# A change to a kernel

A Trainium2 kernel in raw Bass. Each change is traced through the code before it is run; then its result is given, and at the end why.

## The inputs

From the reference program:

~~~python
kernel_name = 'mk_decoder_preln_d4_seqx_r8_60c2d7'
~~~

The reference program's inputs, by name, type and shape:

~~~text
x: float32 [8, 256, 128]
ctx_1024: float32 [8, 64, 128]
mask_SxS2_bk1: bool [256, 64]
mask_BxS2_bk0: bool [8, 64]
mask_BxS2_bf1: bool [8, 64]
L0_attn_wq: float32 [128, 128]
L0_attn_wk: float32 [128, 128]
L0_attn_wv: float32 [128, 128]
L0_attn_wo: float32 [128, 128]
L0_attn_pope_bias: float32 [16, 8]
L0_xattn_W_q: float32 [128, 128]
L0_xattn_b_q: float32 [128]
L0_xattn_W_k: float32 [128, 128]
L0_xattn_b_k: float32 [128]
L0_xattn_W_v: float32 [128, 128]
L0_xattn_b_v: float32 [128]
L0_ffn_ln_g: float32 [128]
L0_ffn_ln_b: float32 [128]
L0_ffn_router_w: float32 [128, 8]
L0_ffn_up_W: float32 [8, 128, 512]
L0_ffn_up_b: float32 [8, 512]
L0_ffn_down_W: float32 [8, 512, 128]
L0_ffn_down_b: float32 [8, 128]
L0_ffn_spec0_W: float32 [2, 512, 512]
L0_ffn_spec0_b: float32 [2, 512]
L0_ffn_ln0_g: float32 [2, 512]
L0_ffn_ln0_b: float32 [2, 512]
L0_ffn_spec1a_W: float32 [2, 512, 256]
L0_ffn_spec1a_b: float32 [2, 256]
L0_ffn_spec1b_W: float32 [2, 256, 512]
L0_ffn_spec1b_b: float32 [2, 512]
L0_ffn_ln1_g: float32 [2, 512]
L0_ffn_ln1_b: float32 [2, 512]
L0_ffn_spec2_W: float32 [2, 512, 512]
L0_ffn_spec2_b: float32 [2, 512]
L1_attn_A_log: float32 [128, 16]
L1_attn_B_p: float32 [128, 16]
L1_attn_C_p: float32 [128, 16]
L1_attn_D_p: float32 [128]
L1_attn_W_dt: float32 [128, 128]
L1_attn_b_dt: float32 [128]
L1_xattn_q_w: float32 [128, 128]
L1_xattn_q_b: float32 [128]
L1_xattn_kv_w: float32 [256, 128]
L1_xattn_kv_b: float32 [256]
L1_xattn_proj_w: float32 [128, 128]
L1_xattn_proj_b: float32 [128]
L1_ffn_w_gate: float32 [512, 128]
L1_ffn_w_up: float32 [512, 128]
L1_ffn_w_down: float32 [128, 512]
L2_attn_Wq: float32 [1024, 128]
L2_attn_Wk: float32 [256, 128]
L2_attn_Wv: float32 [256, 128]
L2_attn_Wo: float32 [128, 1024]
L2_attn_Wkc: float32 [16, 64]
L2_attn_Wg_slc: float32 [16, 128]
L2_attn_Wg_swa: float32 [16, 128]
L2_xattn_Wq: float32 [128, 128]
L2_xattn_bq: float32 [128]
L2_xattn_Wk: float32 [128, 128]
L2_xattn_bk: float32 [128]
L2_xattn_Wv: float32 [128, 128]
L2_xattn_bv: float32 [128]
L2_xattn_Wo: float32 [128, 128]
L2_xattn_bo: float32 [128]
L2_xattn_w1: float32 [64, 3]
L2_xattn_b1: float32 [64]
L2_xattn_w2: float32 [64, 64]
L2_xattn_b2: float32 [64]
L2_xattn_w3: float32 [1, 64]
L2_xattn_b3: float32 [1]
L2_ffn_Wg: float32 [128, 1]
L2_ffn_Wq: float32 [128, 128]
L2_ffn_Wk: float32 [128, 128]
L2_ffn_Wv: float32 [128, 128]
L2_ffn_Wo: float32 [128, 128]
L3_attn_wq: float32 [128, 128]
L3_attn_wk: float32 [128, 32]
L3_attn_wv: float32 [128, 32]
L3_attn_wo: float32 [128, 128]
L3_xattn_g1: float32 [128]
L3_xattn_b1: float32 [128]
L3_xattn_g2: float32 [128]
L3_xattn_b2: float32 [128]
L3_xattn_Wq: float32 [128, 1024]
L3_xattn_Wkv: float32 [128, 2048]
L3_xattn_Wo: float32 [1024, 128]
L3_xattn_bo: float32 [128]
L3_ffn_Wr: float32 [128, 8]
L3_ffn_W1: float32 [8, 128, 512]
L3_ffn_W2: float32 [8, 512, 128]
~~~

## The kernel

This version passes the check below. Parts that the changes do not touch are left out, as marked.

~~~python
from contextlib import ExitStack
from itertools import zip_longest
import numpy as np
import concourse.bass as bass
from concourse import mybir
F32 = mybir.dt.float32
BF16 = mybir.dt.bfloat16
U8 = mybir.dt.uint8
U32 = mybir.dt.uint32
I32 = mybir.dt.int32
ALU = mybir.AluOpType
ACT = mybir.ActivationFunctionType
AX = mybir.AxisListType
B, S, D, SC = 8, 256, 128, 64
QT = S // 128
NT = B * QT
H = 16
# ... lines 18 to 20 left out
class Weights:
    def __init__(self, nc, name, dram, at):
        self.nc, self.dram, self.at = nc, dram, at
        self.stack = ExitStack()
        self.sb = self.stack.enter_context(nc.sbuf_tensor(f"{name}_weights", [128, dram.shape[1]], F32))
        self.loaded = nc.alloc_semaphore(f"{name}_weights_loaded")
# ... lines 27 to 35 left out
class Stage:
    def __init__(self, nc, name):
        self.nc, self.name = nc, name
        self.stack = ExitStack()
        self.sems = []
    def sb(self, name, shape, dt=F32):
        return self.stack.enter_context(self.nc.sbuf_tensor(f"{self.name}_{name}", shape, dt))
    def ps(self, name, shape=(128, 512), dt=F32):
        return self.stack.enter_context(self.nc.psum_tensor(f"{self.name}_{name}", list(shape), dt))
    def sem(self, name):
        s = self.nc.alloc_semaphore(f"{self.name}_{name}")
        self.sems.append(s)
        return s
# ... lines 49 to 52 left out
class Ring:
    def __init__(self, st, name, banks, uses):
        self.banks = [st.ps(f"{name}{i}") for i in range(banks)]
        self.filled = [st.sem(f"{name}{i}_filled") for i in range(banks)]
        self.freed = [st.sem(f"{name}{i}_freed") for i in range(banks)]
        self.n = banks
        self.per = [(uses - i + banks - 1) // banks for i in range(banks)]
    def bank(self, k):
        return self.banks[k % self.n]
    def full(self, k):
        return self.filled[k % self.n]
    def free(self, k):
        return self.freed[k % self.n]
# ... lines 66 to 68 left out
    def wait_free(self, eng, b, k):
        eng.wait_ge(self.free(k), b * self.per[k % self.n] + k // self.n + 1)
    def wait_filled(self, eng, b, k):
        eng.wait_ge(self.full(k), b * self.per[k % self.n] + k // self.n + 1)
    def wait_emptied(self, eng, b, k):
        eng.wait_ge(self.free(k), b * self.per[k % self.n] + k // self.n + 2)
# ... lines 75 to 80 left out
class Lane:
    def __init__(self, st, lane=0, lanes=1, tag=None):
        tag = f"lane{lane}_" if tag is None else tag
        self.nc, self.lane, self.lanes = st.nc, lane, lanes
        self.sb = lambda name, *a: st.sb(tag + name, *a)
        self.ps = lambda name, *a: st.ps(tag + name, *a)
        self.sem = lambda name: st.sem(tag + name)
# ... lines 88 to 95 left out
class Norm:
    def __init__(self, st, x, of=None):
        self.x, self.nc, self.of = x, st.nc, of
        self.batch = st.batch if isinstance(st, Lane) else lambda i: i
        if of:
            st = Lane(st, tag="again_")
        self.stats = st.sb("stats", [128, QT, 6])
        self.mv = st.sb("mv", [128, QT, 2])
        self.veps = st.sb("veps", [128, QT])
        self.rstd = st.sb("rstd", [128, QT])
        self.neghalf = st.sb("neghalf", [128, QT])
        self.xn = st.sb("xn", [128, QT, D])
        self.mv_done = st.sem("mv_done")
        self.veps_done = st.sem("veps_done")
        self.rstd_done = st.sem("rstd_done")
        self.xn_done = st.sem("xn_done")
        self.half_set = st.sem("half_set")
# ... lines 113 to 117 left out
    def take_moments(self, eng, i):
# ... lines 119 to 123 left out
        for t in range(QT):
            eng.bn_aggr(self.mv[:, t, :], self.stats[:, t, :]).then_inc(self.mv_done, 1)
# ... lines 126 to 140 left out
class SelfLane:
    LAG, PR = 2, 3
    SR = 2
    def __init__(self, st, lane, lanes, g, w, ktab, spec):
        self.g, self.w, self.ktab, self.spec = g, w, ktab, spec
        self.d, self.NG, self.causal = spec["d"], spec["groups"], spec["causal"]
        self.nq, self.nk, self.kreps = spec["qchunks"], spec["kchunks"], spec["heads_of_kchunk"]
        self.gates, self.rope = spec["gates"], spec["rope"]
        self.NP = H // 2
        self.NI = self.NP * QT
# ... lines 151 to 155 left out
        self.CH = self.nq + self.nk
# ... lines 157 to 162 left out
        self.share = self.nk * self.kreps == H
        self.act_tile = 1 if self.causal else 0
        st = Lane(st, lane, lanes)
        self.batch = st.batch
        self.R = Ring(st, "r", self.SR, self.SCORES + self.NI)
        self.T = Ring(st, "t", 2, self.OUT + 1)
        self.nrm = Norm(st, g["x"])
        self.xnT = st.sb("xnT", [128, S])
# ... lines 171 to 177 stand in the diff
        self.OT = st.sb("ot", [128, 1 if self.dense else self.NG, S])
        self.nmax = st.sb("nmax", [128, self.PR, 2])
        self.sums = st.sb("sums", [128, self.PR, 2])
        self.rec = st.sb("rec", [128, self.PR, 2])
        self.weight = st.sb("weight", [128, self.PR, 2])
        self.gate = st.sb("gate", [128, QT, 2, H])
        self.gsum = st.sb("gsum", [128, QT, H])
        self.parts, self.joined = st.sem("parts"), st.sem("joined")
        self.soft_abs, self.soft_exp, self.soft_ln = st.sem("soft_abs"), st.sem("soft_exp"), st.sem("soft_ln")
        self.soft_sum = st.sem("soft_sum")
        self.kbd_pool, self.kbd_vector, self.v_set = st.sem("kbd_pool"), st.sem("kbd_vector"), st.sem("v_set")
        self.kbd_scalar = st.sem("kbd_scalar")
# ... lines 190 to 211 left out
    def pool_start(self, pool, b):
        yield
        for k in range(1, self.CH + 1):
            if self.rope:
# ... lines 216 to 222 stand in the diff
        if not self.rope:
            yield
            for c in range(self.nk):
                self.lone_keys(pool, b, c)
            yield
    def pool_items(self, pool, b, first, end):
        for s in range(first, end):
            i = s - 1
            if 0 <= i < self.NI:
# ... lines 232 to 235 left out
                pool.tensor_tensor(P[:, :, 0:n], P[:, :, 0:n],
                                   by[:, i % self.PR, :].unsqueeze(2).to_broadcast([128, 2, n]),
# ... lines 238 to 240 left out
            yield
    def lone_keys(self, pool, b, c):
# ... lines 243 to 249 stand in the diff
                               self.w("kmask")[:, j:j + 2].unsqueeze(2).to_broadcast([128, 2, S]),
                               ALU.mult).then_inc(self.kbd_pool, 1)
    def lone_keys_vector(self, v, b, c):
        kreps = self.kreps
        v.wait_ge(self.joined, b * self.CH + self.nq + c + 1)
        for j in range(kreps):
            h = c * kreps + j
            if h // 2 % 3 == 0:
                one = v.tensor_scalar(self.kbd[:, h, :], self.k_sb[:, c, :], self.w("kmask")[:, j:j + 1], None, ALU.mult)
                if h % 2:
                    one.then_inc(self.kbd_vector, 1)
    def lone_keys_scalar(self, act, b, c):
        kreps = self.kreps
        act.wait_ge(self.joined, b * self.CH + self.nq + c + 1)
        for j in range(kreps):
            h = c * kreps + j
            if h // 2 % 3 == 1:
                one = act.activation(self.kbd[:, h, :], self.k_sb[:, c, :], ACT.Identity, scale=self.w("kmask")[:, j:j + 1])
                if h % 2:
                    one.then_inc(self.kbd_scalar, 1)
    def tensor_start(self, pe, b):
        R, w, g, nv, xnT = self.R, self.w, self.g, self.nv, self.xnT
# ... lines 272 to 305 left out
    def tensor_items(self, pe, b, first, end):
        R, T, g, w, NI, LAG = self.R, self.T, self.g, self.w, self.NI, self.LAG
        for i in range(first, end):
            if i == 0:
                pe.wait_ge(self.joined, b * self.CH + self.nq)
            if i < NI:
                u, qt = divmod(i, QT)
                n = self.keys_of(qt)
                kh = self.khead(2 * u)
                if self.share:
# ... lines 316 to 327 stand in the diff
                                   start=False, stop=True)
                mm.then_inc(R.full(k), 1)
# ... lines 330 to 355 left out
    def products(self, pe, b, gr):
        T, MW, k = self.T, self.MW, self.group_use(gr)
# ... lines 358 to 360 left out
        for u in range(gr * self.per_group, (gr + 1) * self.per_group):
            for hh in range(2):
                h = 2 * u + hh
                j = h % (128 // MW)
                row = MW * gr if self.dense else MW * j
# ... lines 366 to 373 left out
    def pt_copy(self, copy, eng, b, j):
        T = self.T
        u, qt = divmod(j, QT)
# ... lines 377 to 389 left out
    def soft_exponential(self, act, b, k):
        a = self.tmp[:, k - 1, 0, :]
        act.wait_ge(self.soft_abs, b * self.CH + k)
        act.activation(a, a, ACT.Exp, scale=-1.0).then_inc(self.soft_exp, 1)
    def scalar_start(self, act, b):
        R, CH = self.R, self.CH
        R.wait_filled(act, b, 0)
        act.activation(self.xnT[:, :], R.bank(0)[:, 0:S], ACT.Copy).then_inc(R.free(0), 1)
        yield
        for k in range(1, CH + 1):
            if not self.rope:
                R.wait_filled(act, b, k)
                act.activation(self.tmp[:, k - 1, 0, :], R.bank(k)[:, 0:S], ACT.Abs).then_inc(self.soft_abs, 1)
                if k > 1:
                    self.soft_exponential(act, b, k - 1)
            yield
        if self.gates:
            R.wait_filled(act, b, self.G_USE)
            act.activation(self.gate[:, :, :, :], R.bank(self.G_USE)[:, 0:QT * 2 * H]
                           .rearrange("p (t g h) -> p t g h", t=QT, g=2), ACT.Exp, scale=-1.0)\
                .then_inc(R.free(self.G_USE), 1)
        if self.rope and self.share:
            for c in range(self.nk):
                self.lone_keys_scalar(act, b, c)
        yield
        if not self.rope:
            self.soft_exponential(act, b, CH)
            yield
            act.wait_ge(self.soft_exp, b * CH + CH)
# ... lines 419 to 424 left out
    def scalar_items(self, act, b, first, end):
        R, T, NI, LAG = self.R, self.T, self.NI, self.LAG
# ... lines 427 to 446 left out
    def vector_start(self, v, b):
        R, CH, w = self.R, self.CH, self.w
        SCALE = self.d ** -0.5
        yield
        for k in range(1, CH + 1):
            R.wait_filled(v, b, k)
            if self.rope:
                part = self.tmp[:, (k - 1) % 2, :, :]
                scale = SCALE if k <= self.nq else 1.0
                if k > 2:
                    v.wait_ge(self.joined, b * CH + k - 2)
# ... lines 458 to 460 left out
                v.wait_ge(self.parts, b * CH + k)
                v.sem_inc(R.free(k), 1)
            else:
                v.wait_ge(self.soft_abs, b * CH + k)
# ... lines 465 to 509 left out
    def vector_items(self, v, b, first, end):
        R, T, NI, LAG, x = self.R, self.T, self.NI, self.LAG, self.g["x"]
        for i in range(first, end):
# ... lines 513 to 523 left out
            if 0 <= j < NI:
# ... lines 525 to 527 left out
                if self.gates:
                    u, qt = divmod(j, QT)
# ... lines 530 to 547 left out
    NI = H // 2 * QT
# ... lines 549 to 556 left out
def self_attention(nc, g, name, wts, spec):
    LANES = 2
    nk, rope = spec["kchunks"], spec["rope"]
    st = Stage(nc, name)
# ... lines 561 to 565 left out
    lanes = [SelfLane(st, n, LANES, g, w, ktab, spec) for n in range(LANES)]
    with nc.Block(f"{name}_block") as block:
# ... lines 568 to 584 left out
        def _(act):
            if not rope:
                act.wait_ge(tables, 1)
                act.activation(phase[:, 1, :], phase[:, 0, :], ACT.Sin).then_inc(tables, 1)
                act.activation(phase[:, 2, :], phase[:, 0, :], ACT.Sin, scale=0.5).then_inc(tables, 1)
            batches(act, [(ln.scalar_start, ln.scalar_items, ln.STEPS) for ln in lanes])
        @block.vector
        def _(v):
            v.wait_ge(loaded, 16)
            if not rope:
# ... lines 595 to 612 left out
                v.wait_ge(tables, 3 + nk)
# ... lines 614 to 620 left out
class CrossLane:
    HI = 8
# ... lines 623 to 631 stand in the diff
        self.T = Ring(st, "t", 2, 4 if self.stats else self.I0 + NI + 3)
        self.scores = [st.ps(f"s{i}") for i in range(self.SR)]
        self.nrm = Norm(st, g["x"])
        self.xnT = st.sb("xnT", [128, S])
        self.q_sb = st.sb("q", [128, S])
        self.kbd = st.sb("kbd", [128, H, SC])
        self.ctx2 = st.sb("ctx2", [128, 2, SC])
        self.vbd = st.sb("vbd", [128, 2 * (128 + 16)])
        self.P = st.sb("p", [128, NI, HI, SC])
        self.sq = st.sb("sq", [128, NI, HI, SC]) if self.stats else None
        self.PT = st.sb("pt", [128, H // 2, S])
        self.OT = st.sb("ot", [128, S])
        self.over = st.sb("over", [128, S])
        self.top = st.sb("top", [128, NI, HI])
# ... lines 646 to 651 stand in the diff
        self.s_filled, self.top_done, self.sub_done = st.sem("s_filled"), st.sem("top_done"), st.sem("sub_done")
        self.kmask_done = st.sem("kmask_done")
        self.exp_done, self.sum_done, self.rec_done = st.sem("exp_done"), st.sem("sum_done"), st.sem("rec_done")
        self.p_done, self.sq_done, self.rows_done = st.sem("p_done"), st.sem("sq_done"), st.sem("rows_done")
        self.added = st.sem("added")
    def sync_setup(self, sp):
        self.T.credit(sp)
        sp.sem_inc(self.sub_done, self.SR)
# ... lines 660 to 668 left out
    def pool(self, pool, b):
        HI, NI, P = self.HI, self.NI, self.P
        pool.wait_ge(self.kmask_done, b + 1)
        self.lone_keys(pool, b, 1).then_inc(self.kbd_pool, 1)
# ... lines 673 to 684 left out
    def tensor(self, pe, b):
        HI, NI, T, w, g = self.HI, self.NI, self.T, self.w, self.g
# ... lines 687 to 690 left out
        mm.then_inc(T.full(self.XT), 1)
        yield
# ... lines 693 to 702 stand in the diff
            if i == 0:
                T.wait_emptied(pe, b, self.Q)
            if i < NI:
                t, hh = divmod(i, 2)
                if i < 2:
                    pe.wait_ge(self.kbd_pool if i else self.kbd_vector, b + 1)
                pe.wait_ge(self.sub_done, b * NI + i + 1)
                bank = self.scores[i % self.SR]
                mm = pe.matmul(bank[:, :], self.q_sb[:, t * 128:t * 128 + 128],
                               self.kbd[:, hh * HI:hh * HI + HI, :], start=True, stop=(self.mode != "plain"))
                if self.mode == "plain":
                    mm = pe.matmul(bank[:, :].rearrange("p (h k) -> p h k", h=HI), g["onesb"][:, :],
# ... lines 715 to 720 stand in the diff
                T.wait_free(pe, b, self.I0 + i)
                for m in range(4):
                    mm = pe.transpose(T.bank(self.I0 + i)[:, m * 128:m * 128 + 128],
                                      self.P[:, i, 2 * m:2 * m + 2, :], g["ident"][:, :])
# ... lines 725 to 731 stand in the diff
            for f in range(3):
                for t in range(QT):
                    mm = pe.matmul(T.bank(k)[0:64, 0:H], self.w1s[:, f * 64:f * 64 + 64],
                                   self.row[:, f, 2 * t:2 * t + 2, :], start=(n == 0), stop=(n == 3 * QT - 1))
# ... lines 736 to 738 left out
        else:
            k = self.I0 + NI
            pe.wait_ge(self.v_half, 2 * b + 2)
            T.wait_emptied(pe, b, k - 2)
            T.wait_emptied(pe, b, k - 1)
            for n, left in enumerate((self.vbd, w("ones"))):
                T.wait_free(pe, b, k + n)
                for m in range(4):
                    for gr in range(2):
                        at = (128 * gr + 32 * m) if n == 0 else 32 * gr
                        mm = pe.matmul(T.bank(k + n)[32 * m:32 * m + 32, 0:S], left[:, at:at + 32],
                                       self.PT[:, 4 * gr + m, :], start=(gr == 0), stop=(gr == 1),
                                       tile_position=(0, 32 * m))
# ... lines 752 to 761 left out
    def scalar(self, act, b):
        NI, T = self.NI, self.T
        T.wait_filled(act, b, self.XT)
        act.activation(self.xnT[:, :], T.bank(self.XT)[:, 0:S], ACT.Copy).then_inc(T.free(self.XT), 1)
        yield
        T.wait_filled(act, b, self.Q)
        act.activation(self.q_sb[:, :], T.bank(self.Q)[:, 0:S], ACT.Identity, scale=self.SCALE[self.mode],
# ... lines 769 to 774 stand in the diff
                act.activation(self.sq[:, i, :, :], self.P[:, i, :, :], ACT.Square, bias=self.g["minus_mean"][:, :])\
                    .then_inc(self.sq_done, 1)
            i = s - 2
            if 0 <= i < NI and not self.stats:
                t, hh = divmod(i, 2)
                T.wait_filled(act, b, self.I0 + i)
                act.activation(self.PT[:, 4 * hh:4 * hh + 4, t * 128:t * 128 + 128],
# ... lines 782 to 787 left out
            yield
    def vector(self, v, b):
# ... lines 790 to 814 stand in the diff
            if i < NI:
                v.wait_ge(self.s_filled, b * NI + i + 1)
# ... lines 817 to 824 stand in the diff
                src = self.row[:, 1, i, :] if self.stats else self.top[:, i, :]
                v.wait_ge(self.top_done, b * NI + i + 1)
                v.tensor_tensor(P[:, i, :, :], sv, src.unsqueeze(2).to_broadcast([128, HI, SC]),
                                ALU.subtract).then_inc(self.sub_done, 1)
            i = s - 2
            if 0 <= i < NI and self.stats:
                v.wait_ge(self.exp_done, b * NI + i + 1)
                v.tensor_reduce(self.sums[:, i, :], P[:, i, :, :], AX.X, ALU.add).then_inc(self.sum_done, 1)
                v.wait_ge(self.sum_done, b * NI + i + 1)
                v.reciprocal(self.rec[:, i, :], self.sums[:, i, :]).then_inc(self.rec_done, 1)
# ... lines 835 to 841 stand in the diff
                self.nrm.norm_rows(v, b + 1)
            yield
        if self.stats:
            k = self.I0
            T.wait_filled(v, b, k)
            v.tensor_copy(g["hidden"][:, c, :], T.bank(k)[0:64, 0:H]).then_inc(T.free(k), 1)
            yield
        else:
# ... lines 850 to 861 left out
            v.tensor_tensor(x[:, bass.ds(QT * c, QT), :], x[:, bass.ds(QT * c, QT), :],
                            w("ob").unsqueeze(1).to_broadcast([128, QT, D]), ALU.add).then_inc(self.added, 1)
            yield
    SCALE = {"plain": (D // H) ** -0.5, "stats": (D // H) ** -0.5, "tempered": 1.0}
def cross_attention(nc, g, name, wts, mode):
    LANES = 2
    SCALE = CrossLane.SCALE[mode]
    st = Stage(nc, name)
    w, loaded = wts.of, wts.loaded
    kT = st.sb("kT", [128, B, SC])
    qbias = st.sb("qbias", [128, 1])
# ... lines 873 to 879 stand in the diff
        def _(sp):
# ... lines 881 to 892 left out
        def _(pe):
            pe.wait_ge(loaded, 16)
            pe.matmul(kps[:, :], w("k"), g["ctxT"][:, :, :], start=True, stop=True).then_inc(kT_filled, 1)
# ... lines 896 to 901 left out
        def _(act):
            act.wait_ge(loaded, 16)
            act.activation(qbias[:, :], w("qb"), ACT.Copy, scale=SCALE).then_inc(set_up, 1)
# ... lines 905 to 911 left out
        def _(v):
            v.wait_ge(loaded, 16)
            if mode == "stats":
                for f, n in enumerate((SC * S, S, (SC - 1) * S)):
                    v.tensor_scalar(w1s[:, f * 64:f * 64 + 64], w("w1")[:, f * 64:f * 64 + 64], 1.0 / n, None,
# ... lines 917 to 919 left out
                ln.nrm.take_moments(v, 0)
# ... lines 921 to 926 stand in the diff
def temperature(nc, g, wts):
    st = Stage(nc, "temp")
    loaded = wts.loaded
    ps = st.ps("ps")
    N = B * H
# ... lines 932 to 938 left out
    def w(key, rows=64):
        return wts.of(key)[0:rows, :]
    with nc.Block("temp_block") as block:
        @block.scalar
        def _(act):
# ... lines 944 to 949 left out
            act.activation(lt[:, :], lt[:, :], ACT.Exp, scale=-1.0).then_inc(clipped, 1)
# ... lines 951 to 975 left out
class L0_xattn_lane:
    XT, Q, V, SCORES, PTURNED, OUT = 0, 1, 2, 3, 4, 5
    def __init__(self, st, lane, lanes, g, w, kT, qbias, keep, fill):
        self.g, self.w, self.kT, self.qbias, self.keep, self.fill = g, w, kT, qbias, keep, fill
        st = Lane(st, lane, lanes)
        self.batch = st.batch
        self.T = Ring(st, "t", 2, self.OUT + QT)
        self.nrm = Norm(st, g["x"])
        self.xnT = st.sb("xnT", [128, S])
        self.q_sb = st.sb("q", [128, S])
        self.ctx1 = st.sb("ctx1", [128, 2, SC])
        self.v_sb = st.sb("v", [2 * SC, D])
        self.P = st.sb("p", [128, QT, SC])
        self.P2 = st.sb("p2", [128, QT, SC])
        self.PT = st.sb("pt", [QT * SC, 128])
        self.top = st.sb("top", [128, QT])
        self.sums = st.sb("sums", [128, QT])
        self.rec = st.sb("rec", [128, QT])
        self.ctx1_done, self.masked, self.top_done = st.sem("ctx1_done"), st.sem("masked"), st.sem("top_done")
        self.less_top, self.exp_done, self.sum_done = st.sem("less_top"), st.sem("exp_done"), st.sem("sum_done")
        self.rec_done, self.p_done = st.sem("rec_done"), st.sem("p_done")
# ... lines 997 to 1000 left out
        T, w = self.T, self.w
# ... lines 1002 to 1035 left out
        T = self.T
# ... lines 1037 to 1052 left out
        T, w, P, x, c = self.T, self.w, self.P, self.g["x"], self.batch(b)
        v.tensor_copy(self.ctx1[:, :, :], self.g["ctxT"][:, c, :].unsqueeze(1).to_broadcast([128, 2, SC]))\
# ... lines 1055 to 1088 left out
def L0_xattn(nc, g, wts):
    LANES = 4
    st = Stage(nc, "l0x")
    w, loaded = wts.of, wts.loaded
    qbias = st.sb("qbias", [128, 1])
    kT = st.sb("kT", [128, B, SC])
# ... lines 1095 to 1099 left out
    lanes = [L0_xattn_lane(st, n, LANES, g, w, kT, qbias, keep, fill) for n in range(LANES)]
# ... lines 1101 to 1145 left out
class L1_ffn_lane:
# ... lines 1147 to 1149 left out
    def __init__(self, st, lane, lanes, g, wq, wmean):
        self.g, self.wq, self.wmean = g, wq, wmean
        F, FC = self.F, self.FC
        st = Lane(st, lane, lanes)
        self.batch = st.batch
        self.nrm = Norm(st, g["x"])
        self.amax = st.sb("amax", [128, QT])
        self.ascale = st.sb("ascale", [128, QT])
        self.xr = st.sb("xr", [128, QT, D])
        self.xr2 = st.sb("xr2", [128, QT, D])
        self.xq = st.sb("xq", [128, QT, D], BF16)
        self.xqT = st.sb("xqT", [128, S], BF16)
        self.back = st.sb("back", [128, QT, 3])
        self.gate = st.sb("gate", [128, QT, F])
        self.h = st.sb("h", [128, QT, F])
        self.hr = st.sb("hr", [128, QT, F])
        self.hq = st.sb("hq", [128, QT, F], BF16)
        self.hqT = st.sb("hqT", [128, QT, FC, 128], BF16)
        self.hmax = st.sb("hmax", [128, QT])
        self.hscale = st.sb("hscale", [128, QT])
        self.tps = st.ps("tps", (128, 1024), BF16)
        self.gps, self.ups, self.yps = st.ps("gps"), st.ps("ups"), st.ps("yps")
        self.xstep, self.xq_done = st.sem("xstep"), st.sem("xq_done")
        self.xT_filled, self.xT_done = st.sem("xT_filled"), st.sem("xT_done")
        self.g_filled, self.u_filled = st.sem("g_filled"), st.sem("u_filled")
        self.gate_done, self.h_done = st.sem("gate_done"), st.sem("h_done")
        self.hstep, self.hq_done = st.sem("hstep"), st.sem("hq_done")
        self.hT_filled, self.hT_done = st.sem("hT_filled"), st.sem("hT_done")
        self.y_filled, self.y_done = st.sem("y_filled"), st.sem("y_done")
# ... lines 1179 to 1183 left out
        for bank, n, sem in ((self.gps, 0, self.g_filled), (self.ups, 1, self.u_filled)):
# ... lines 1185 to 1299 left out
    LANES = 2
    F = L1_ffn_lane.F
    st = Stage(nc, "l1f")
# ... lines 1303 to 1310 left out
    lanes = [L1_ffn_lane(st, n, LANES, g, wq, wmean) for n in range(LANES)]
# ... lines 1312 to 1366 left out
    LANES = 4
# ... lines 1368 to 1370 left out
    st = Stage(nc, "l1a")
# ... lines 1372 to 1384 left out
    lanes = [Lane(st, n, LANES) for n in range(LANES)]
# ... lines 1386 to 1483 left out
            v.tensor_tensor(BA[:, :], BA[:, :], w("B"), ALU.mult).then_inc(aset, 1)
# ... lines 1485 to 1488 left out
            v.tensor_scalar(diag_D[:, :], ident[:, :], w("D"), None, ALU.mult).then_inc(cols_done, 1)
# ... lines 1490 to 1558 left out
class L2_ffn_lane:
    C, HI = S // 2, 4
    NI = H // HI
    SR = 2
    XT, GATE, PICK, QK, V, SELT, ITEM = 0, 1, 2, 3, 4, 5, 6
    AV, SUM, PROJ, BACK = ITEM + NI, ITEM + NI + 1, ITEM + NI + 2, ITEM + NI + 3
    GS = 5
    def __init__(self, st, lane, lanes, g, w):
        self.g, self.w = g, w
        C, NI, HI = self.C, self.NI, self.HI
        st = Lane(st, lane, lanes)
        self.batch = st.batch
        self.T = Ring(st, "t", 2, self.BACK + 1)
        self.scores = [st.ps(f"s{i}") for i in range(self.SR)]
        self.nrm = Norm(st, g["x"])
        self.xnT = st.sb("xnT", [128, S])
        self.gates = st.sb("gates", [128, S])
        self.junk = st.sb("junk", [128, 3 * QT, S])
        self.own = st.sb("own", [128, QT])
        self.above = st.sb("above", [128, QT])
        self.equal = st.sb("equal", [128, QT])
        self.rank = st.sb("rank", [128, QT])
        self.sel = st.sb("sel", [128, QT, C])
        self.selT = st.sb("selT", [C, S])
        self.picked = st.sb("picked", [128, C])
        self.q_sb = st.sb("q", [128, C])
        self.k_sb = st.sb("k", [128, C])
        self.kbd = st.sb("kbd", [128, H, C])
        self.v_sb = st.sb("v", [C, 4, 160])
        self.P = st.sb("p", [128, NI, HI, C])
        self.PT = st.sb("pt", [C, NI, HI, C])
        self.OT = st.sb("ot", [128, C])
        self.o_sb = st.sb("o_sb", [C, D])
        self.top = st.sb("top", [128, NI, HI])
        self.over = st.sb("over", [128, C])
        self.v_set, self.gstep, self.sel_done = st.sem("v_set"), st.sem("gstep"), st.sem("sel_done")
        self.kbd_vector, self.kbd_pool = st.sem("kbd_vector"), st.sem("kbd_pool")
        self.s_filled, self.top_done = st.sem("s_filled"), st.sem("top_done")
        self.sub_done, self.exp_done = st.sem("sub_done"), st.sem("exp_done")
# ... lines 1598 to 1602 left out
        T, C, HI, NI = self.T, self.C, self.HI, self.NI
# ... lines 1604 to 1613 left out
    def tensor(self, pe, b):
        T, C, HI, NI, w, ident, sel = self.T, self.C, self.HI, self.NI, self.w, self.g["ident"], self.sel
        XT, GATE, PICK, QK, V, SELT, ITEM = self.XT, self.GATE, self.PICK, self.QK, self.V, self.SELT, self.ITEM
# ... lines 1617 to 1660 left out
        for k, left in ((self.AV, lambda i: self.v_sb[:, i, :]), (self.SUM, lambda i: w("ones"))):
            T.wait_free(pe, b, k)
            for i in range(NI):
                for m in range(HI):
                    mm = pe.matmul(T.bank(k)[32 * i:32 * i + 32, 0:C], left(i)[:, 32 * m:32 * m + 32],
                                   self.PT[:, i, m, :], start=(m == 0), stop=(m == HI - 1),
                                   tile_position=(0, 32 * i))
# ... lines 1668 to 1680 left out
    def scalar(self, act, b):
        T, C, HI, NI = self.T, self.C, self.HI, self.NI
        XT, GATE, PICK, QK, SELT, ITEM = self.XT, self.GATE, self.PICK, self.QK, self.SELT, self.ITEM
# ... lines 1684 to 1715 left out
    def vector(self, v, b):
        T, C, HI, NI, GS, w, ident = self.T, self.C, self.HI, self.NI, self.GS, self.w, self.g["ident"]
# ... lines 1718 to 1754 left out
        for s in range(NI + 2):
            i = s
            if i < NI:
                v.wait_ge(self.s_filled, b * NI + i + 1)
                v.tensor_reduce(self.top[:, i, :], self.scores[i % self.SR][:, :].rearrange("p (h k) -> p h k", h=HI),
                                AX.X, ALU.max).then_inc(self.top_done, 1)
            i = s - 1
            if 0 <= i < NI:
                v.wait_ge(self.top_done, b * NI + i + 1)
# ... lines 1764 to 1783 left out
def L2_ffn(nc, g, wts):
    LANES = 2
    st = Stage(nc, "l2f")
    w, loaded = wts.of, wts.loaded
    lanes = [L2_ffn_lane(st, n, LANES, g, w) for n in range(LANES)]
    with nc.Block("l2f_block") as block:
        @block.sync
        def _(sp):
            for ln in lanes:
                ln.T.credit(sp)
                sp.sem_inc(ln.sub_done, ln.SR)
# ... lines 1795 to 1824 left out
class L3_xattn_lane:
    d, NP, INNER = 64, H // 2, 1024
    NI = NP * QT
    K = SC + S
    LAG, PR = 2, 3
    XT, Q0 = 0, 1
    K0 = Q0 + 4
# ... lines 1832 to 1834 left out
    OUT = I0 + 4 * NP
    def __init__(self, st, lane, lanes, g, w, cnT):
        self.g, self.w, self.cnT = g, w, cnT
        NP, K = self.NP, self.K
        st = Lane(st, lane, lanes)
        self.batch = st.batch
        self.T = Ring(st, "t", 2, self.OUT + 1)
        self.scores = st.ps("s", (128, 1024))
        self.nrm = Norm(st, g["x"])
        self.nrm2 = Norm(st, g["x"], of=self.nrm)
        self.xnT = st.sb("xnT", [128, S])
        self.ctx2 = st.sb("ctx2", [128, 2, SC])
        self.q_sb = st.sb("q", [128, NP, S])
        self.kbd = st.sb("kbd", [128, H, K])
        self.v_sb = st.sb("v", [128, QT, H, self.d])
        self.vc = st.sb("vc", [128, NP, 128])
        self.P = [st.sb(f"p{i}", [128, 2, K]) for i in range(self.PR)]
        self.Pc = [st.sb(f"pc{i}", [128, 2, SC]) for i in range(self.PR)]
        self.PT = [st.sb(f"pt{i}", [128, 2, QT, S]) for i in range(2)]
        self.PTc = [st.sb(f"ptc{i}", [128, S]) for i in range(2)]
        self.OT = st.sb("ot", [128, NP, S])
        self.nmax = st.sb("nmax", [128, self.PR, 2])
        self.sums = st.sb("sums", [128, self.PR, 2])
        self.rec = st.sb("rec", [128, self.PR, 2])
        self.ctx2_done, self.vc_half, self.v_set = st.sem("ctx2_done"), st.sem("vc_half"), st.sem("v_set")
        self.s_filled, self.max_done, self.exp_done = st.sem("s_filled"), st.sem("max_done"), st.sem("exp_done")
        self.rec_done, self.p_done, self.added = st.sem("rec_done"), st.sem("p_done"), st.sem("added")
# ... lines 1862 to 1865 left out
    def sync_setup(self, sp):
        self.T.credit(sp)
        sp.sem_inc(self.exp_done, 1)
# ... lines 1869 to 1889 left out
    def tensor(self, pe, b):
        T, w, g, xnT, NI, NP, LAG, K = self.T, self.w, self.g, self.xnT, self.NI, self.NP, self.LAG, self.K
# ... lines 1892 to 1908 left out
        for c in range(NP):
# ... lines 1910 to 1913 left out
            pe.matmul(T.bank(k)[:, SC:K], wk, xnT[:, :], start=True, stop=True).then_inc(T.full(k), 1)
# ... lines 1915 to 1922 left out
        pe.wait_ge(self.ctx2_done, b + 1)
# ... lines 1924 to 1931 left out
        for i in range(NI + LAG + 1):
            if i < NI:
                u, qt = divmod(i, QT)
                n = self.keys_of(qt)
                pe.wait_ge(self.exp_done, b * NI + i + 1)
                for j in range(2):
                    so = self.scores[:, j * 512:j * 512 + n]
                    pe.matmul(so, self.q_sb[:, u, qt * 128:qt * 128 + 128], self.kbd[:, 2 * u + j, 0:n],
                              start=True, stop=False)
                    pe.matmul(so[:, n - 128:n], g["identb"][:, :], g["tri"][:, :], start=False, stop=False)
                    mm = pe.matmul(so[:, 0:SC], g["onesb"][:, :], g["hide"][:, c0, :], start=False, stop=True)
                mm.then_inc(self.s_filled, 1)
            j = i - LAG - 1
# ... lines 1945 to 1947 left out
            if 0 <= j < NI:
                u, qt = divmod(j, QT)
                nb = qt + 1
# ... lines 1951 to 1975 left out
    def products(self, pe, b, u):
        T, k = self.T, self.use_of(u, 3)
# ... lines 1978 to 1982 left out
        for hh in range(2):
            for kt in range(QT):
                mm = pe.matmul(o[64 * hh:64 * hh + 64, 128 * kt:S], self.v_sb[:, kt, 2 * u + hh, :],
                               self.PT[u % 2][:, hh, kt, 128 * kt:S], start=False, stop=(kt == QT - 1),
                               tile_position=(0, 64 * hh), skip_group_check=True)
        mm.then_inc(T.full(k), 1)
    def scalar(self, act, b):
        T, w, NI, LAG, K = self.T, self.w, self.NI, self.LAG, self.K
# ... lines 1991 to 1994 left out
        for n in range(4):
            k = self.Q0 + n
            T.wait_filled(act, b, k)
            act.activation(self.q_sb[:, 2 * n:2 * n + 2, :], T.bank(k)[:, :].rearrange("p (c q) -> p c q", c=2),
                           ACT.Copy, scale=self.d ** -0.5).then_inc(T.free(k), 1)
            yield
        for c in range(self.NP):
            if c % 2:
                T.wait_filled(act, b, self.K0 + c)
                for j in range(2):
                    kk = act.activation(self.kbd[:, 2 * c + j, :], T.bank(self.K0 + c)[:, 0:K], ACT.Copy,
                                        scale=w("kmask")[:, j:j + 1])
                kk.then_inc(T.free(self.K0 + c), 1)
            yield
        for n in range(2 * QT):
            t, hf = divmod(n, 2)
            k = self.V0 + n
            T.wait_filled(act, b, k)
            act.activation(self.v_sb[:, t, 8 * hf:8 * hf + 8, :],
                           T.bank(k)[:, :].rearrange("p (h d) -> p h d", d=self.d), ACT.Copy).then_inc(T.free(k), 1)
# ... lines 2015 to 2017 left out
        for i in range(NI + LAG + 1):
            if i < NI:
                n, m = self.keys_of(i % QT), i % self.PR
                act.wait_ge(self.max_done, b * NI + i + 1)
                if i >= self.PR:
                    u, qt = divmod(i - self.PR, QT)
                    T.wait_filled(act, b, self.use_of(u, 2 * qt))
# ... lines 2025 to 2034 left out
        T, k, nb = self.T, self.use_of(u, qt), qt + 1
# ... lines 2036 to 2042 left out
    def vector(self, v, b):
        T, w, x, NI, LAG, K, c0 = self.T, self.w, self.g["x"], self.NI, self.LAG, self.K, self.batch(b)
        v.tensor_copy(self.ctx2[:, :, :], self.cnT[:, c0, :].unsqueeze(1).to_broadcast([128, 2, SC]))\
            .then_inc(self.ctx2_done, 1)
        yield
        for n in range(4):
            yield
        for c in range(self.NP):
            if c % 2 == 0:
                T.wait_filled(v, b, self.K0 + c)
                for j in range(2):
                    kk = v.tensor_scalar(self.kbd[:, 2 * c + j, :], T.bank(self.K0 + c)[:, 0:K],
                                         w("kmask")[:, j:j + 1], None, ALU.mult)
                kk.then_inc(T.free(self.K0 + c), 1)
            yield
        for n in range(2 * QT):
            yield
        for hf in range(2):
            k = self.VC0 + hf
# ... lines 2062 to 2071 left out
        for i in range(NI + LAG + 1):
# ... lines 2073 to 2078 left out
            if i < NI:
                n = self.keys_of(i % QT)
                v.wait_ge(self.s_filled, b * NI + i + 1)
                v.tensor_reduce(self.nmax[:, i % self.PR, :],
                                self.scores[:, :].rearrange("p (j k) -> p j k", j=2)[:, :, 0:n],
                                AX.X, ALU.max, negate=True).then_inc(self.max_done, 1)
# ... lines 2085 to 2089 left out
            if 0 <= j < NI:
                u, qt = divmod(j, QT)
# ... lines 2092 to 2114 left out
        v.tensor_tensor(x[:, bass.ds(QT * c0, QT), :], x[:, bass.ds(QT * c0, QT), :],
                        w("ob").unsqueeze(1).to_broadcast([128, QT, D]), ALU.add).then_inc(self.added, 1)
        yield
def L3_xattn(nc, g, wts):
    LANES = 2
    CT = B * SC // 128
    st = Stage(nc, "l3x")
# ... lines 2122 to 2131 left out
    lanes = [L3_xattn_lane(st, n, LANES, g, w, cnT) for n in range(LANES)]
    cps = lanes[0].scores
    with nc.Block("l3x_block") as block:
# ... lines 2135 to 2164 left out
        def _(act):
            act.wait_ge(loaded, 16)
            act.wait_ge(cfilled, 1)
            act.activation(cnT[:, :, :], cps[:, 0:CT * 128].rearrange("p (b k) -> p b k", b=B), ACT.Identity,
                           scale=w("g2"), bias=w("b2")).then_inc(cn_done, 1)
# ... lines 2170 to 2208 left out
    st = Stage(nc, name)
    w, loaded = wts.of, wts.loaded
    LANES = 4
    lanes = [Lane(st, n, LANES) for n in range(LANES)]
# ... lines 2213 to 2453 left out
    st = Stage(nc, name)
# ... lines 2455 to 2468 left out
    at = {label: k for k, label in enumerate(order)}
    R = Ring(st, "r", 8, len(order))
# ... lines 2471 to 2487 left out
    more = st.sb("more", [128, QT, E, E])
    same = st.sb("same", [128, QT, E, E])
# ... lines 2490 to 2680 left out
                    v.tensor_tensor(same[:, t, :, :], same[:, t, :, :], w("earlier").rearrange("p (j i) -> p j i", i=E),
                                    ALU.mult).then_inc(rt, 1)
# ... lines 2683 to 2768 left out
    at, n = {}, 0
    for key, a in parts.items():
        at[key] = (n, a.shape[1])
# ... lines 2772 to 2816 left out
    a, at = pack({"q": i[p + "W_q"].T, "qb": i[p + "b_q"][:, None], "k": i[p + "W_k"].T, "kb": i[p + "b_k"][:, None],
                  "v": i[p + "W_v"].T, "vb": rows_of(i[p + "b_v"])})
# ... lines 2819 to 2828 left out
def pack_L2_ffn(i):
    p = "L2_ffn_"
    before = np.concatenate([np.arange(S)[None, :] < 128 * t + np.arange(128)[:, None] for t in range(QT)], 1)
    return pack({"gate": np.broadcast_to(i[p + "Wg"], (128, 128)), "q": i[p + "Wq"], "k": i[p + "Wk"],
                 "v": i[p + "Wv"], "o": i[p + "Wo"], "kmask": heads_on(128, 8, 16), "ones": np.tile(np.repeat([1, 0], [8, 32]), (128, 4)),
# ... lines 2834 to 2840 left out
    a, at = pack({"r": i["L3_ffn_Wr"], "expert": rows_of(np.tile(np.arange(8), NT)),
                  "below": np.arange(128)[:, None] < np.arange(128)[None, :]})
# ... lines 2843 to 2846 left out
    of = lambda a: np.concatenate(list(a), 1)
# ... lines 2848 to 2878 left out
def program(nc, stages, dram, ats, x_in, out):
    with ExitStack() as ctx:
# ... lines 2881 to 2892 left out
        ctxT = kept("ctxT", [128, B, SC])
        minus_mean = kept("minus_mean", [128, 1])
        st = Stage(nc, "in")
# ... lines 2896 to 2949 left out
        st = Stage(nc, "out")
# ... lines 2951 to 2971 left out
def build(nc, arrays, ats, stages):
    dram = {n: nc.dram_tensor(n, list(a.shape), mybir.dt.from_np(a.dtype), kind="ExternalInput").ap()
# ... lines 2974 to 2984 left out
~~~

## The check

Each version is built for the chip and then run in the instruction-level simulator with its race detector on. The run must end, and the outputs must be finite and agree with the reference within bounds. A version can fail by a data race, a semaphore race, a deadlock, NaN or inf, wrong values, a read of memory that it has not written, or a refusal by the build. The simulator fills memory that was never written with NaN and refuses most reads of bytes that still belong to an earlier tile.

## Change 1, to the kernel above

~~~diff
--- before.py
+++ after.py
@@ -171,7 +171,7 @@
         self.q_sb = st.sb("q", [128, self.nq, S])
         self.k_sb = st.sb("k", [128, self.nk, S])
         self.tmp = st.sb("tmp", [128, 2 if self.rope else self.CH, 2, S])
-        self.kbd = st.sb("kbd", [128, self.nk * self.kreps, S])
+        self.kbd = st.sb("kbd", [128, H, S]) if self.share else None
         self.v_sb = st.sb("v", [128, QT, self.NG, 5 * self.MW] if self.dense else [128, QT, self.nv // self.d, self.MW])
         self.P = [st.sb(f"p{i}", [128, 2, S]) for i in range(self.PR)]
         self.PT = [st.sb(f"pt{i}", [128, 2, QT, S]) for i in range(self.NB)]
@@ -216,7 +216,7 @@
                 part = self.tmp[:, (k - 1) % 2, :, :]
                 pool.wait_ge(self.parts, b * self.CH + k)
                 pool.tensor_tensor(self.chunk(k), part[:, 0, :], part[:, 1, :], ALU.add).then_inc(self.joined, 1)
-                if k > self.nq:
+                if k > self.nq and self.share:
                     self.lone_keys(pool, b, k - 1 - self.nq)
             yield
         yield
@@ -243,7 +243,7 @@
         kreps = self.kreps
         pool.wait_ge(self.joined, b * self.CH + self.nq + c + 1)
         for j in range(0, kreps, 2):
-            if self.share and (c * kreps + j) // 2 % 3 != 2:
+            if (c * kreps + j) // 2 % 3 != 2:
                 continue
             pool.tensor_tensor(self.kbd[:, c * kreps + j:c * kreps + j + 2, :],
                                self.k_sb[:, c, :].unsqueeze(1).to_broadcast([128, 2, S]),
@@ -316,12 +316,19 @@
                     by, turn = (self.kbd_vector, self.kbd_scalar, self.kbd_pool), kh // 2 % 3
                     pe.wait_ge(by[turn], b * ((self.NP + 2 - turn) // 3) + kh // 6 + 1)
                 else:
-                    pe.wait_ge(self.kbd_pool, b * (self.nk * self.kreps // 2) + kh // 2 + 1)
+                    pe.wait_ge(self.joined, b * self.CH + self.nq + kh // 2 + 1)
                 k = self.SCORES + i
                 R.wait_free(pe, b, k)
                 so = R.bank(k)[:, :].rearrange("p (j k) -> p j k", j=2)[:, :, 0:n]
-                mm = pe.matmul(so, self.q_sb[:, u * self.nq // self.NP, qt * 128:qt * 128 + 128],
-                               self.kbd[:, kh:kh + 2, 0:n], start=True, stop=not self.causal)
+                if self.share:
+                    mm = pe.matmul(so, self.q_sb[:, u * self.nq // self.NP, qt * 128:qt * 128 + 128],
+                                   self.kbd[:, kh:kh + 2, 0:n], start=True, stop=not self.causal)
+                else:
+                    for hh in range(2):
+                        lo = 64 * hh
+                        mm = pe.matmul(so[:, hh, :], self.q_sb[lo:lo + 64, u, qt * 128:qt * 128 + 128],
+                                       self.k_sb[lo:lo + 64, kh // 2, 0:n], start=True, stop=not self.causal,
+                                       tile_position=(lo, 0))
                 if self.causal:
                     mm = pe.matmul(so[:, :, n - 128:n], g["identb"][:, :],
                                    g["tri"][:, :].unsqueeze(1).to_broadcast([128, 2, 128]),
@@ -623,9 +630,10 @@
     NI = QT * H // HI
     SR = 2
     XT, Q, V, I0 = 0, 1, 2, 3
-    def __init__(self, st, lane, lanes, g, w, kT, qbias, w1s, mode):
+    def __init__(self, st, lane, lanes, g, w, kT, ksum, qbias, w1s, mode):
         self.g, self.w, self.kT, self.qbias, self.w1s, self.mode = g, w, kT, qbias, w1s, mode
         self.stats = mode == "stats"
+        self.ksum = ksum
         st = Lane(st, lane, lanes)
         self.batch = st.batch
         HI, NI = self.HI, self.NI
@@ -646,6 +654,8 @@
         self.sums = st.sb("sums", [128, NI, HI])
         self.rec = st.sb("rec", [128, NI, HI])
         self.row = st.sb("row", [128, 3, NI, HI]) if self.stats else None
+        self.kbd_sum = st.sb("kbd_sum", [128, H]) if self.stats else None
+        self.kbd_summed = st.sem("kbd_summed")
         self.kmask = st.sb("kmask", [128, H])
         self.kbd_vector, self.kbd_pool, self.ctx2_done = st.sem("kbd_vector"), st.sem("kbd_pool"), st.sem("ctx2_done")
         self.v_set, self.v_half = st.sem("v_set"), st.sem("v_half")
@@ -693,10 +703,11 @@
         T.wait_emptied(pe, b, self.XT)
         T.wait_free(pe, b, self.Q)
         pe.matmul(T.bank(self.Q)[:, 0:S], w("q"), self.xnT[:, :], start=True, stop=True).then_inc(T.full(self.Q), 1)
-        pe.wait_ge(self.ctx2_done, b + 1)
-        T.wait_free(pe, b, self.V)
-        pe.matmul(T.bank(self.V)[:, 0:D], self.ctx2[:, :, :], w("v"), start=True, stop=True)\
-            .then_inc(T.full(self.V), 1)
+        if not self.stats:
+            pe.wait_ge(self.ctx2_done, b + 1)
+            T.wait_free(pe, b, self.V)
+            pe.matmul(T.bank(self.V)[:, 0:D], self.ctx2[:, :, :], w("v"), start=True, stop=True)\
+                .then_inc(T.full(self.V), 1)
         yield
         for s in range(NI + 3):
             i = s
@@ -715,6 +726,13 @@
                                    g["pad"][:, self.batch(b), :].unsqueeze(1).to_broadcast([128, HI, SC]),
                                    start=False, stop=True)
                 mm.then_inc(self.s_filled, 1)
+            if s == 1 and self.stats:
+                pe.wait_ge(self.kbd_summed, b + 1)
+                T.wait_free(pe, b, self.V)
+                for t in range(QT):
+                    mm = pe.matmul(T.bank(self.V)[:, t * H:t * H + H], self.q_sb[:, t * 128:t * 128 + 128],
+                                   self.kbd_sum[:, :], start=True, stop=True)
+                mm.then_inc(T.full(self.V), 1)
             i = s - 2
             if 0 <= i < NI and not self.stats:
                 pe.wait_ge(self.exp_done, b * NI + i + 1)
@@ -725,7 +743,9 @@
                 mm.then_inc(T.full(self.I0 + i), 1)
             yield
         if self.stats:
-            pe.wait_ge(self.rows_done, b * 3 * NI + 3 * NI)
+            T.wait_emptied(pe, b, self.V)
+            pe.wait_ge(self.top_done, b * NI + NI)
+            pe.wait_ge(self.rows_done, b * NI + NI)
             k = self.I0
             T.wait_free(pe, b, k)
             n = 0
@@ -769,6 +789,10 @@
                        bias=self.qbias[:, :]).then_inc(T.free(self.Q), 1)
         yield
         for s in range(NI + 3):
+            if s == 1 and self.stats:
+                T.wait_filled(act, b, self.V)
+                act.activation(self.row[:, 0, :, :], T.bank(self.V)[:, 0:QT * H].rearrange("p (i h) -> p i h", h=self.HI),
+                               ACT.Copy).then_inc(T.free(self.V), 1)
             i = s - 3
             if i >= 0 and self.stats:
                 act.wait_ge(self.p_done, b * NI + i + 1)
@@ -790,25 +814,31 @@
         HI, NI, T, w, g, P = self.HI, self.NI, self.T, self.w, self.g, self.P
         d = D // H
         x, c = g["x"], self.batch(b)
-        v.tensor_copy(self.ctx2[:, :, :], g["ctxT"][:, c, :].unsqueeze(1).to_broadcast([128, 2, SC]))\
-            .then_inc(self.ctx2_done, 1)
+        if not self.stats:
+            v.tensor_copy(self.ctx2[:, :, :], g["ctxT"][:, c, :].unsqueeze(1).to_broadcast([128, 2, SC]))\
+                .then_inc(self.ctx2_done, 1)
         if self.mode == "tempered":
             v.tensor_tensor(self.kmask[:, :], w("kmask"), g["factor"][:, c, :], ALU.mult).then_inc(self.kmask_done, 1)
         else:
             v.tensor_copy(self.kmask[:, :], w("kmask")).then_inc(self.kmask_done, 1)
         v.wait_ge(self.kmask_done, b + 1)
         self.lone_keys(v, b, 0).then_inc(self.kbd_vector, 1)
-        yield
-        T.wait_filled(v, b, self.V)
-        for j in range(2):
+        if self.stats:
+            T.wait_free(v, b, self.V)
+            v.tensor_tensor(self.kbd_sum[:, :], w("kmask"), self.ksum[:, bass.ds(c, 1)].to_broadcast([128, H]), ALU.mult)\
+                .then_inc(self.kbd_summed, 1)
+        yield
+        for j in range(0 if self.stats else 2):
+            T.wait_filled(v, b, self.V)
             lo = 64 * j
             vv = T.bank(self.V)[lo:lo + 64, 0:D].rearrange("p (g m j e) -> p g m j e", g=2, j=2, e=d)[:, :, :, j, :]
             bb = w("vb")[lo:lo + 64, :].rearrange("p (g m j e) -> p g m j e", g=2, j=2, e=d)[:, :, :, j, :]
             to = self.vbd[lo:lo + 64, :].rearrange("p (g x) -> p g x", g=2)[:, :, 0:128]
             to = to.rearrange("p g (m c) -> p g m c", c=32)[:, :, :, d * j:d * j + d]
             v.tensor_tensor(to, vv, bb, ALU.add).then_inc(self.v_half, 1)
-        v.wait_ge(self.v_half, 2 * b + 2)
-        v.sem_inc(T.free(self.V), 1)
+        if not self.stats:
+            v.wait_ge(self.v_half, 2 * b + 2)
+            v.sem_inc(T.free(self.V), 1)
         yield
         for s in range(NI + 3):
             i = s
@@ -817,8 +847,6 @@
                 sv = self.scores[i % self.SR][:, :].rearrange("p (h k) -> p h k", h=HI)
                 dst = self.row[:, 1, i, :] if self.stats else self.top[:, i, :]
                 v.tensor_reduce(dst, sv, AX.X, ALU.max).then_inc(self.top_done, 1)
-                if self.stats:
-                    v.tensor_reduce(self.row[:, 0, i, :], sv, AX.X, ALU.add).then_inc(self.rows_done, 1)
             i = s - 1
             if 0 <= i < NI:
                 sv = self.scores[i % self.SR][:, :].rearrange("p (h k) -> p h k", h=HI)
@@ -835,7 +863,7 @@
             i = s - 3
             if i >= 0 and self.stats:
                 v.wait_ge(self.sq_done, b * NI + i + 1)
-                v.tensor_reduce(self.row[:, 2, i, :], self.sq[:, i, :, :], AX.X, ALU.add).then_inc(self.rows_done, 2)
+                v.tensor_reduce(self.row[:, 2, i, :], self.sq[:, i, :, :], AX.X, ALU.add).then_inc(self.rows_done, 1)
             if s == NI + 1:
                 self.nrm.take_moments(v, b + 1)
             if s == NI + 2:
@@ -873,7 +901,9 @@
     w1s = st.sb("w1s", [128, 3 * 64]) if mode == "stats" else None
     set_up, w1s_done = st.sem("set_up"), st.sem("w1s_done")
     kT_filled, kT_done = st.sem("kT_filled"), st.sem("kT_done")
-    lanes = [CrossLane(st, n, LANES, g, w, kT, qbias, w1s, mode) for n in range(LANES)]
+    ksum = st.sb("ksum", [128, B]) if mode == "stats" else None
+    ksum_done = st.sem("ksum_done")
+    lanes = [CrossLane(st, n, LANES, g, w, kT, ksum, qbias, w1s, mode) for n in range(LANES)]
     kps = lanes[0].scores[0]
     with nc.Block(f"{name}_block") as block:
         @block.sync
@@ -921,6 +951,9 @@
             for ln in lanes:
                 ln.nrm.norm_rows(v, 0)
             v.wait_ge(kT_done, 1)
+            if mode == "stats":
+                v.tensor_reduce(ksum[:, :], kT[:, :, :], AX.X, ALU.add).then_inc(ksum_done, 1)
+                v.wait_ge(ksum_done, 1)
             with v.Fori(0, B // LANES) as i:
                 in_turn(*(ln.vector(v, i) for ln in lanes))
     st.close()
~~~

### Trace

1. The hunks, in order.
   - `kbd` becomes `[128, H, S]` if `share`, else `None`.
   - The rope branch of `pool_start` calls `lone_keys` only if `share`.
   - `lone_keys` always skips pairs whose turn is not 2.
   - `tensor_items`, non-share: the wait moves from `kbd_pool` to `joined`. One matmul over both heads becomes two 64-row matmuls at `tile_position=(lo, 0)`, into the two halves of one R bank.
   - `CrossLane` takes `ksum` and adds `kbd_sum` and `kbd_summed`.
   - PE skips the old V use for stats. At `s == 1` it fills V with `q_sb` times `kbd_sum`.
   - The final PE waits change to `T.free(V)`, `top_done` and a smaller `rows_done`.
   - ScalarE copies V into `row[:, 0]`.
   - VectorE drops the ctx2 and vbd work and the add-reduce for stats, builds `kbd_sum`, and increments `rows_done` by 1.
   - `cross_attention` allocates `ksum` and `ksum_done`; VectorE reduces `kT` before its loop.

2. `kbd` as `None`. Non-share uses include `tensor_items` (the new branch avoids it) and `pool_start`. The rope call is guarded. The non-rope call `self.lone_keys(pool, b, c)` is not, so a non-rope non-share spec would subscript `None` at build. `scalar_start` tests `if self.rope and self.share`, which suggests that the non-share spec is a rope one; the spec lines are left out. For share, `nk * kreps == H`, so the shape is unchanged and the skip in `lone_keys` has the same effect as before.

3. Does the new `joined` wait cover `k_sb`? The target is `b * CH + nq + kh // 2 + 1`. For batch 0 and `kh = 0` it is nq + 1: all q chunks and key chunk 0 have been joined. For `kh = 2` it is nq + 2. Pool increments once per chunk, in chunk order, on the writing instruction. The chunk indexing needs two heads per chunk, which agrees with 64-row halves and with `q_sb[..., u]` when `nq == NP`. RAW holds.

4. Can Pool overwrite `k_sb` for b+1 under PE reads of b? Pool's join waits for `parts`, which VectorE raises after `R.wait_filled(v, b, k)`. PE fills that bank for b+1 after its score matmuls of b, and the Trainium skill's TensorE page says that matmuls complete in program order. `q_sb` is protected by the same chain, so this closes.

5. The two new score matmuls. `so` is `R.bank(k)` split as `j=2`: head 0 takes columns 0 to 255 and head 1 takes 256 to 511 of one 2 KiB bank. Each output spans all 128 partitions, hence four quadrants. Operand starts 0 and 64 agree with the row tile positions. Contracting rows lo to lo+63 equals the old masked product when `kmask` splits at 64.

6. Does the accumulation survive two starts? Both pass `start=True, stop=not self.causal`. The Trainium skill's PSUM page says that a start clears the written bits of the whole bank in every quadrant written. Trace with `qt = 0`, `n = 128` (causal):
   - hh=0 clears the bank, writes columns 0 to 127 and sets their bits.
   - hh=1 clears the bank again, including head 0's bits, and writes columns 256 to 383.
   - The mask matmul, `so[:, :, n - 128:n]` with `start=False`, reaches columns 0 to 127 and 256 to 383. Head 1's bits are set, so the mask is added. Head 0's bits are clear, so the mask overwrites its scores.

   The even head of each pair then holds only the triangle mask. At `qt = 1`, `n = 256`, head 0 keeps columns 0 to 127 and loses 128 to 255. The softmax stays finite, but the scores no longer depend on q and k there. The old single matmul had one start over both halves and did not have this fault.

7. Is the branch reached with `causal` true? The spec dictionaries are left out. The added code keeps `stop=not self.causal`, and the mask matmul follows both branches. A non-share causal spec meets step 6 on every schedule. A non-causal spec meets no later `start=False`, and both halves stand. A check on open groups may exist, since `skip_group_check=True` appears elsewhere; its rule is not printed.

8. Row tiles 0 and 64 also write the same bank and quadrants back to back. The same page warns that different row tiles must not access one bank at the same time, and that on the chip this raises a collision or gives wrong sums. No wait separates the pair. Whether the simulator reports it cannot be read from the code, so this is a second possible fault.

9. Cross stats, V ring. Uses XT, Q, V and I0 are 0 to 3 over two banks, so bank 0 serves XT and V and `per` is 2. At b=0 the credit makes `free(0)` 1, XT's copy makes it 2, and V's `wait_free` asks for 2. ScalarE's V copy makes it 3, and `wait_emptied(V)` asks for 3. At b=1 these become 4, 4, 5 and 5. There is one fill and one free per use, so the counts close.

10. `kbd_sum` is rewritten after `T.wait_free(v, b, self.V)`. That needs XT of b copied, which follows PE's XT of b, itself after PE's V matmuls of b-1. WAR closes. Could this wait hang? XT needs the normalised rows, which VectorE finished in the previous iteration or in setup, and PE waits for `kbd_summed` only at `s == 1`. No printed cycle arises.

11. V's two matmuls start in one bank at columns 0 to 15 and 16 to 31, but each is complete by itself. The second clears bits, not data, and nothing accumulates later. `.then_inc` on the last covers both.

12. Value and layout: column `t*16 + hh*8 + h` equals `i*8 + h` with `i = 2t + hh`, so the rearrange with `h=8` fits `row[:, 0]` at NI = 4. The product of q with the masked key sum is the sum of the scores, and the stats mode has no pad matmul. PSUM to SBUF through ScalarE is legal.

13. `rows_done` now gets 4 per batch and PE asks for `4b + 4`. `top_done` gets 4, and `free(V)` covers `row[:, 0]`. ScalarE overwrites `row[:, 0]` for b+1 only after PE fills V of b+1, hence after the hidden matmuls of b. `ksum` is written after `kT_done`, with `ksum_done` waited before the loop. The removed `ctx2_done` increments go with a guarded PE wait, and the VectorE waits on `v_half` are guarded too.

14. Weighing: the cross rewrite closes throughout. The riskiest change is the pair of starts in one bank followed by the shared mask accumulation. The forecast is wrong values in the causal non-share heads. The doubt is whether the unseen spec is causal; otherwise the version likely passes, barring the collision of step 8.

Verdict before the run: it gives wrong values (chance of passing: 41 in 100).

### Result

The version failed with a data race.

~~~text
PsumBankConflict: PSUM bank conflict (core 0): PE WRITE(l2a_lane0_r0) and the earlier PE WRITE(l2a_lane0_r0) both use PSUM bank 0, partitions 0-31, and nothing orders them: the earlier instruction is PE instruction #3620 and engine PE is only synchronized with PE instructions through #3616. PSUM collision: two Tensor Engine matmuls from different row tiles (stationary operands at SBUF partitions 0 and 64, tiling mode 64x128) write the same PSUM bank quadrant (partitions 0-127 and 0-127) without ordering. The PE array runs different row tiles of one tiling mode concurrently; on trn2 this is NRT error 1004 (PSUM_COLLISION) at 4 or more fp32 columns per matmul and silently wrong sums at 1-2 columns.
Prior Instruction I-6885 :  PE Matmult wait:S[l2a_lane0_r0_freed]>=R[PE_tmp_6882] out=[dt.float32@l2a_lane0_r0_set:[[512, 128], [1, 128]]] in=[dt.float32@l2a_lane0_k_set:[[1024, 64], [1, 128]], dt.float32@l2a_lane0_q_set:[[2048, 64], [1, 128]]] start_tensor_calc=True stop_tensor_calc=False tile_size=(64, 128) tile_position=(0, 0) 
Current Instruction I-6886 :  PE Matmult out=[dt.float32@l2a_lane0_r0_set+256:[[512, 128], [1, 128]]] in=[dt.float32@l2a_lane0_k_set+65536:[[1024, 64], [1, 128]], dt.float32@l2a_lane0_q_set+131072:[[2048, 64], [1, 128]]] start_tensor_calc=True stop_tensor_calc=False tile_size=(64, 128) tile_position=(64, 0) 
~~~

## Trying a fix

Step 8 found it: I-6885 and I-6886 are the `hh` pair, row tiles 0 and 64, both writing `l2a_lane0_r0`. Their `stop_tensor_calc=False` confirms `causal`, so step 6 applies too. The repair needs a completion wait between heads, and each head's mask before the next start.

~~~diff
--- before.py
+++ after.py
@@ -188,4 +188,5 @@
         self.kbd_pool, self.kbd_vector, self.v_set = st.sem("kbd_pool"), st.sem("kbd_vector"), st.sem("v_set")
         self.kbd_scalar = st.sem("kbd_scalar")
+        self.half_scored = st.sem("half_scored")
         self.max_done = st.sem("max_done")
         self.rec_done, self.weight_done, self.p_done = st.sem("rec_done"), st.sem("weight_done"), st.sem("p_done")
@@ -327,8 +328,15 @@
                     for hh in range(2):
                         lo = 64 * hh
+                        if hh:
+                            pe.wait_ge(self.half_scored, b * NI + i + 1)
                         mm = pe.matmul(so[:, hh, :], self.q_sb[lo:lo + 64, u, qt * 128:qt * 128 + 128],
                                        self.k_sb[lo:lo + 64, kh // 2, 0:n], start=True, stop=not self.causal,
                                        tile_position=(lo, 0))
-                if self.causal:
+                        if self.causal:
+                            mm = pe.matmul(so[:, hh, n - 128:n], g["identb"][:, :], g["tri"][:, :],
+                                           start=False, stop=True)
+                        if hh == 0:
+                            mm.then_inc(self.half_scored, 1)
+                if self.causal and self.share:
                     mm = pe.matmul(so[:, :, n - 128:n], g["identb"][:, :],
                                    g["tri"][:, :].unsqueeze(1).to_broadcast([128, 2, 128]),
~~~

Head 0's last matmul raises `half_scored` once per item, and head 1 waits for `b * NI + i + 1`, so the row tiles are ordered. Each mask is added before the next start clears the bits, and finished data survives that clear. The next increment comes after the wait. Remaining risks are a group check on two starts in one bank, the unordered mask after a row tile, and the unseen head mapping. A pass is more likely than not. Chance of passing: 77 in 100.

The patched version passed the check.

The pass confirms the wait on `half_scored` and the patched group order together; the patched version was not run on a chip. It cures the collision and keeps the change's row tiles, without masked keys. It gives up the overlap of the two row tiles of an item. The try says that the repair needs a completion wait, but a PSUM bank for each head would also keep the row tiles apart. Mending the masks as well was not tested alone, so the run does not prove that step 6's fault would have failed the check.

## Why change 1 failed

The deciding rule stands in the message and on the Trainium skill's PSUM page: different row tiles may not write one bank quadrant at the same time, and disjoint columns do not help. Before the change, one matmul over all 128 rows of `kbd` left no second row tile, and its one start covered both heads. The fault is real on the chip too, as the message's error 1004 says.

The trace in hindsight. Step 8 found the reported pair but called it "a second possible fault" and added "Whether the simulator reports it cannot be read from the code". The check states that a race detector is on, and it met the conflict at the second matmul, before any output could be compared.

Step 14 then ranked step 6 first and gave the verdict of wrong values. Step 7's "both halves stand" for a non-causal spec is also too strong, because the collision does not depend on `causal`.

Step 6 remains sound by the PSUM page, but its wrong values were never seen: the first run stopped earlier, and the patched version finishes head 0's mask before the second start.

To carry over. When one matmul is split into row tiles of one tiling mode, check that each row tile writes its own PSUM bank, or at least its own bank quadrant, or that a wait or an explicit drain orders the writes. Disjoint columns of one bank quadrant are not enough, and a start in the second half also clears the first half's written bits in the quadrants that it writes, so the first half's accumulation has to be finished before it, or the second start left out.
